# A change to a kernel

A Trainium2 kernel in raw Bass for eight cores. Each change is traced through the code before it is run; then its result is given, and at the end why.

## The inputs

From the reference program:

~~~python
kernel_name = 'mk_macaron_d1_jaxref_4096_70c49c'
~~~

The reference program's inputs, by name, type and shape, before any split over the cores:

~~~text
L0_attn_x: float32 [2, 4096, 4096]
L0_attn_Wq: float32 [4096, 4096]
L0_attn_Wk: float32 [128, 4096]
L0_attn_Wv: float32 [128, 4096]
L0_attn_Wo: float32 [4096, 4096]
L0_ffn_W_base: float32 [4096, 4096]
L0_ffn_b_base: float32 [4096]
L0_ffn_W_router: float32 [8, 4096]
L0_ffn_A: float32 [8, 16, 4096]
L0_ffn_B: float32 [8, 4096, 16]
~~~

## The kernel

This version passes the check below. Parts that the changes do not touch are left out, as marked.

~~~python
import numpy as np
import concourse.bass as bass
import concourse.mybir as mybir
from concourse.bass_utils import run_bass_kernel_spmd
from contextlib import ExitStack
F32 = mybir.dt.float32
BF16 = mybir.dt.bfloat16
AX = mybir.AxisListType
ALU = mybir.AluOpType
ACT = mybir.ActivationFunctionType
D = 4096
NC = 32
# ... lines 13 to 17 left out
SCALE = 1.0 / float(np.sqrt(128.0))
EPS = 1e-5
AW = 56784
def resh(ap, shape):
    names = [chr(97 + i) for i in range(len(shape))]
    return ap.rearrange("p (" + " ".join(names) + ") -> p " + " ".join(names),
                        **{n: s for n, s in zip(names, shape)})
class Region:
    def __init__(self, t, off, words):
        self.t, self.off, self.end = t, off, off + words
    def f32(self, words, shape=None):
        o = self.off
        self.off += words
        assert self.off <= self.end, (self.off, self.end)
        ap = self.t[:, o:o + words]
        return resh(ap, shape) if shape else ap
    def bf16(self, n, shape=None):
        ap = self.f32((n + 1) // 2).bitcast(BF16)
        return resh(ap, shape) if shape else ap
    def sub(self, words):
        o = self.off
        self.off += words
        assert self.off <= self.end, (self.off, self.end)
        return Region(self.t, o, words)
    def again(self):
        return Region(self.t, self.off, self.end - self.off)
# ... lines 44 to 50 stand in the diff
    wo_h = dt("wo", [NC, 128, D])
    wk_h = dt("wk", [128, D])
    wv_h = dt("wv", [128, D])
    wa_h = dt("wa", [128, D])
    wr_h = dt("wr", [128, NC * 8])
# ... lines 56 to 68 left out
    PS = E(nc.psum_tensor("PS", [128, 4096], F32))
    bank = lambda b: PS[:, b * 512:(b + 1) * 512]
    bankh = lambda b: PS[:, b * 512:(b + 1) * 512].bitcast(BF16)
    tk = lambda t: slice(t * 512, (t + 1) * 512)
    root = Region(arena, 0, AW)
    cst = root.sub(1488)
    XCR = [root.sub(8192) for _ in range(3)]
    OR = root.sub(16384)
    WR = [root.sub(2048) for _ in range(3)]
    SGR = root.sub(4096)
    KVR = root.sub(4096)
    xc = [r.again().bf16(NC * 512, (NC, 512)) for r in XCR]
    wring = [r.bf16(NC * 128, (NC, 128)) for r in WR]
    stg_r = SGR.again()
    stg = [stg_r.f32(2048) for _ in range(2)]
    idb = cst.bf16(128)
    onesb = cst.bf16(128)
    onesf = cst.f32(128)
    one1 = cst.f32(1)
    eps1 = cst.f32(1)
    eps4 = cst.f32(1)
    bh = cst.f32(NC)
# ... lines 91 to 93 left out
    eyef = cst.f32(128)
# ... lines 95 to 98 left out
    msk = cst.f32(32, (4, 8))
    m1 = cst.f32(4)
    m2 = cst.f32(4)
    dm = cst.f32(4)
    p1 = cst.f32(4)
# ... lines 104 to 130 stand in the diff
    OT = OR.again().bf16(2 * H * 512, (2, H, 512))
    x1r = XCR[1].again()
    f2 = dict(ar=x1r.bf16(NC * 136, (NC, 136)), bb=x1r.bf16(D),
              xs=[x1r.f32(512) for _ in range(4)], tmp=[x1r.f32(512) for _ in range(2)],
              hw=x1r.bf16(OWN))
    kv2 = KVR.again()
    f2.update(acc1=kv2.f32(1024), acc2=kv2.f32(1024), sqs=[kv2.f32(512) for _ in range(2)],
              rh=kv2.f32(1024))
    FF = {"f1": f1, "wo": f2, "f2": f2}
# ... lines 140 to 152 left out
    x2v = XCR[2].again().f32(8192)
    xbuf = [KVR.again().f32(4096), x2v[:, 0:4096], x2v[:, 4096:8192], SGR.again().f32(4096)]
    up0 = XCR[0].again().f32(8192)
    x2s = [up0[:, 4096 + k * 1024:4096 + (k + 1) * 1024] for k in range(4)]
    x2s += [x2v[:, k * 1024:(k + 1) * 1024] for k in range(8)]
# ... lines 158 to 170 stand in the diff
    C = {n: 0 for n in NAMES}
    def up(name, key, by=1):
        C[name] += by
        T[name, key] = C[name]
        return S[name], by
# ... lines 176 to 182 stand in the diff
    HALF = {key: m for m, key in enumerate(halves)}
    def half_src(key):
        k, hf = key
        cols = slice(hf * 2048, (hf + 1) * 2048)
        if k in ("wa", "wa2"):
# ... lines 188 to 201 left out
    def half_dst(key):
        k, hf = key
# ... lines 204 to 221 left out
    EV = [("f1",) + p for p in order1] + [("wo",) + p for p in ordero] + [("f2",) + p for p in order2]
# ... lines 223 to 232 left out
    for of in range(32):
        tile_last[of] = ("mk", ("f1", of, 2 if of < 29 else 1))
        tile_last[TO + of] = ("mout", ("wo", of, 1))
        tile_last[TF + of] = ("mk", ("f2", of, 1))
    tile_last[TK] = ("mkv", (1, 0))
# ... lines 238 to 248 stand in the diff
    for n in range(48):
        x1_after.append([])
        while nx < 48 and nx - (8 if nx < 36 else 4) <= n:
            x1_after[n].append(nx)
            nx += 1
# ... lines 254 to 286 left out
    def sync(sy):
        sy.dma_start(out=eyef, in_=eye_h).then_inc(*up("cst", 0, 16))
        sy.dma_start(out=bh, in_=bb_h).then_inc(*up("cst", 1, 16))
        sy.dma_start(out=vmf, in_=vm_h).then_inc(*up("cst", 2, 16))
        sy.dma_start(out=a01, in_=a01_h).then_inc(*up("cst", 3, 16))
        sy.dma_start(out=rst, in_=wr_h).then_inc(*up("cst", 4, 16))
        def half(*key):
            m = HALF[key]
# ... lines 295 to 313 stand in the diff
            stage, of, t = EV[n]
            k = n % 4
            if stage == "wo" and n - 96 < 4:
                sy.wait_ge(*at("mq", NU - 1))
            elif n >= 4:
                sy.wait_ge(*at("st%d" % k, n - 4))
                before, before_of, _ = EV[n - 4]
                if before != "f2":
                    sy.wait_ge(*at("sq", n - 4))
                    if before_of < 29:
                        sy.wait_ge(*at("acc", ("a1", n - 4)))
            if stage == "f2":
                m = EN["wo", of, t]
                sy.wait_ge(*at("st%d" % (m % 4), m))
            src = {"f1": xr_h, "wo": x1h, "f2": x2h}[stage]
            sy.dma_start(out=FF[stage]["xs"][k], in_=src[t, of]).then_inc(*up("xs%d" % k, n, 16))
        def x1_load(n):
            t, c = x1_seq[n]
            k = x1_slot[n]
            earlier = [j for j in range(n) if x1_slot[j] == k]
            if earlier:
                sy.wait_ge(*at(c1(earlier[-1]), earlier[-1]))
            for of in (c, c + 1):
                m = EN["f1", of, t]
# ... lines 338 to 374 stand in the diff
        tile(4)
        tile(5)
        n = 13
        for of in range(3, 29):
            if of + 3 < 32:
                tile(of + 3)
            for t in range(3):
                residual(n)
# ... lines 383 to 405 left out
        def table(t, j, earlier):
            sy.wait_ge(*at("mk", ("f1", 31, 1)))
            if earlier is not None:
                sy.wait_ge(*at("tables", (earlier, 1)))
            sy.dma_start(out=csr[2 * j], in_=cos_h[t]).then_inc(*up("cs%d" % j, (t, 0), 16))
            sy.dma_start(out=csr[2 * j + 1], in_=sin_h[t]).then_inc(*up("cs%d" % j, (t, 1), 16))
# ... lines 412 to 426 left out
        def x2_load(n):
            t, c = x2_seq[n]
            k = x2_slot[n]
            if n >= 20:
                sy.wait_ge(*at(c2(n - 8), n - 8))
# ... lines 432 to 452 left out
        for of in range(1, 29):
# ... lines 454 to 501 left out
        for of in range(3, 32):
            if of > 3 and of + 3 < 32:
                tile(TF + of + 3)
            for t in range(2):
                if (of, t) != (3, 0):
                    residual(n)
                    n += 1
            if of == 3:
                tile(TF + 6)
# ... lines 511 to 525 stand in the diff
            f = FF[stage]
            xs = f["xs"][n % 4]
            dst = {"f1": x1h, "wo": x2h, "f2": out_h}[stage]
            q.wait_ge(*at("evac", n))
            q.dma_start(out=dst[t, of], in_=xs).then_inc(*up("st%d" % (n % 4), n, 16))
            if sums:
                a1 = f["acc1"][:, tk(t)]
                a2 = f["acc2"][:, tk(t)]
                if (stage, t) in last_sum:
                    q.wait_ge(*at("acc", ("a2", last_sum[stage, t])))
                q.tensor_tensor(a1, a1, xs, ALU.add).then_inc(*up("acc", ("a1", n)))
# ... lines 537 to 554 stand in the diff
        def center1(first, count):
            for n in range(first, first + count):
                if n % 4 == 3:
                    t, c = x1_seq[n]
                    q.wait_ge(*at("rg%d" % x1_slot[n], n))
                    q.wait_ge(*at("meanback", ("f1", t)))
                    q.wait_ge(*at("mk", ("f1", 31, t)))
                    q.tensor_tensor(xc[t][:, c:c + 2, :], resh(ring4[x1_slot[n]], (2, 512)),
                                    f1["acc1"][:, tk(t)].unsqueeze(1).broadcast_to([128, 2, 512]),
                                    ALU.subtract).then_inc(*up("c1p", n))
# ... lines 565 to 580 left out
        for u in range(NU):
# ... lines 582 to 584 left out
            q.tensor_tensor(qrb[u % 2], rt1[u % 2], rt2[u % 2], ALU.add).then_inc(*up("qadd", u))
        q.wait_ge(*at("acczero", "wo"))
        q.drain()
        store("wo", 0, 0)
        store("wo", 0, 1)
        for of in range(1, 29):
            for t in range(2):
                store("wo", of, t)
        def center2(first, count):
            for n in range(first, first + count):
                if n % 4 == 3:
# ... lines 596 to 604 left out
                    q.tensor_tensor(xc3[t][:, c:c + 2, :], resh(x2s[x2_slot[n]], (2, 512)),
                                    f2["acc1"][:, tk(t)].unsqueeze(1).broadcast_to([128, 2, 512]),
                                    ALU.subtract).then_inc(*up("c2p", n))
# ... lines 608 to 617 left out
        for of, t in order2:
# ... lines 619 to 621 left out
    def scalar(a):
        def cast(*key, parts=1, behind=None):
            m = HALF[key]
            k, hf = key
            if behind is not None:
                a.wait_ge(*behind)
            a.wait_ge(*at("stg%d" % (m % 2), m))
            if not isinstance(k, str) and k >= 3 and hf == 0:
                a.wait_ge(*at(*tile_last[k - 3]))
            src, dst = resh(stg[m % 2], (16, 128)), half_dst(key)
            n = 16 // parts
            for j in range(parts - 1):
                a.activation(dst[:, j * n:(j + 1) * n, :], src[:, j * n:(j + 1) * n, :], ACT.Copy)
            a.activation(dst[:, 16 - n:16, :], src[:, 16 - n:16, :], ACT.Copy).then_inc(*up("cast", m))
# ... lines 636 to 663 stand in the diff
        def sq(stage, of, t):
            n = EN[stage, of, t]
            f = FF[stage]
            a.wait_ge(*at("evac", n))
            if stage == "wo" and n - 96 < 2:
                a.wait_ge(*at("acczero", "wo"))
            elif n >= 2:
                a.wait_ge(*at("acc", ("a2", n - 2)))
            a.activation(f["sqs"][n % 2], f["xs"][n % 4], ACT.Square).then_inc(*up("sq", n))
        def late(stage, of, t):
# ... lines 674 to 676 left out
            a.wait_ge(*at("evac", n))
            ps, po, pt = EV[n - 2]
            if po < 29:
                a.wait_ge(*at("acc", ("a2", n - 2)))
            else:
                a.wait_ge(*at("mstat", (ps, pt, po - 29)))
            a.activation(s[:, 0:512], f["xs"][n % 4], ACT.Copy)
            a.activation(s[:, 512:1024], f["xs"][n % 4], ACT.Square).then_inc(*up("sq", n))
        def stat(stage, t, mb):
            f = FF[stage]
# ... lines 687 to 727 stand in the diff
            for t in range(3):
                sq("f1", of, t)
        tile(31)
        late("f1", 29, 2)
# ... lines 732 to 744 left out
        def rs1(t):
            a2 = f1["acc2"][:, tk(t)]
            a.wait_ge(*at("varback", ("f1", t)))
            a.activation(a2, a2, ACT.Ln, bias=eps1, scale=1.0).then_inc(*up("ln", ("f1", t)))
            a.wait_ge(*at("ln", ("f1", t)))
            a.activation(a2, a2, ACT.Exp, scale=-0.5).then_inc(*up("rs1", t))
# ... lines 751 to 755 left out
        def ocopy(u):
# ... lines 757 to 763 left out
            a.activation(OT[:, u % 2, u // 2, :], bankh(7)[:, 0:512], ACT.Copy).then_inc(*up("ocopy", u))
        def sigmoid(u, k):
# ... lines 766 to 768 left out
            a.activation(sgb[u % 2][:, k * 512:(k + 1) * 512], bank(sc_bank(u, k)), ACT.Sigmoid,
                         scale=SCALE).then_inc(*up("sig", (u, k)))
# ... lines 771 to 783 left out
        for of in range(1, 29):
# ... lines 785 to 809 left out
        def rs2(t):
            rh = f2["rh"][:, tk(t)]
            a.wait_ge(*at("varback", ("wo", t)))
            a.activation(rh, f2["acc2"][:, tk(t)], ACT.Ln, bias=eps4, scale=4.0).then_inc(*up("ln", ("wo", t)))
            a.wait_ge(*at("ln", ("wo", t)))
            a.activation(rh, rh, ACT.Exp, scale=-0.5).then_inc(*up("rs1", ("wo", t)))
# ... lines 816 to 824 left out
        for of in range(3, 30):
            if of > 3:
                tile(TF + of + 2)
            if of == 3:
                tile(TF + 5)
    def vector(v):
        v.memset(onesb, 1.0 / D)
# ... lines 832 to 852 stand in the diff
            v.wait_ge(*at("mlow", (stage, t, 3)))
            v.tensor_copy(ltm, arv[:, :, 128:136])
            v.drain()
            v.reduce_max(m1, ltm, axis=AX.X)
            v.drain()
            v.tensor_tensor(eq1, ltm, b8(m1), ALU.is_equal)
            v.drain()
            v.scalar_tensor_tensor(msk, eq1, -1e30, ltm, ALU.mult, ALU.add)
            v.drain()
# ... lines 862 to 871 stand in the diff
            v.drain()
            v.tensor_tensor(eq1, eq1, eq2, ALU.add)
            v.drain()
            h4 = resh(hwt, (4, 8, 16))
            if (stage, t) != ("f1", 0):
                v.wait_ge(*at("mhwt", (stage, t - 1) if t > 0 else ("f1", 2)))
            for p in range(3):
                v.tensor_tensor(h4[:, p], resh(arv[:, p, 0:128], (8, 16)),
                                eq1[:, p, :].unsqueeze(2).broadcast_to([128, 8, 16]), ALU.mult)
            v.tensor_tensor(h4[:, 3], resh(arv[:, 3, 0:128], (8, 16)),
                            eq1[:, 3, :].unsqueeze(2).broadcast_to([128, 8, 16]),
                            ALU.mult).then_inc(*up("hwt", (stage, t)))
        def evac(stage, of, t):
            key = (stage, of, t)
            n = EN[key]
            f = FF[stage]
            xs = f["xs"][n % 4]
            b = bank(bank_of(key))
            v.wait_ge(*at("mout", key))
# ... lines 891 to 898 stand in the diff
                v.scalar_tensor_tensor(xs, b, bh[:, of:of + 1], xs, ALU.add, ALU.add).then_inc(*up("evac", n))
        def varback(stage, t, sb):
            a2 = FF[stage]["acc2"][:, tk(t)]
# ... lines 902 to 920 stand in the diff
        def center1(first, count):
            for n in range(first, first + count):
                if n % 4 != 3:
                    t, c = x1_seq[n]
                    v.wait_ge(*at("rg%d" % x1_slot[n], n))
                    if n % 16 == 0:
                        v.wait_ge(*at("meanback", ("f1", t)))
                        v.wait_ge(*at("mk", ("f1", 31, t)))
                    v.tensor_tensor(xc[t][:, c:c + 2, :], resh(ring4[x1_slot[n]], (2, 512)),
                                    bank(MB[t][0]).unsqueeze(1).broadcast_to([128, 2, 512]),
                                    ALU.subtract).then_inc(*up("c1v", n))
# ... lines 932 to 948 left out
        def tables(t, j):
            a2 = f1["acc2"][:, tk(t)]
            v.wait_ge(*at("cs%d" % j, (t, 1)))
            v.wait_ge(*at("rs1", t))
            v.tensor_tensor(tab[t][0], csr[2 * j], a2, ALU.mult)
            v.tensor_tensor(tab[t][1], csr[2 * j + 1], a2, ALU.mult).then_inc(*up("tables", (t, 1)))
            v.drain()
# ... lines 956 to 959 left out
        def keys(t):
# ... lines 961 to 964 left out
            rotate(bank(kv_bank[t][0]), tab[t], f1["tmp"][0], f1["tmp"][1]).then_inc(*up("kvhalf", (t, 0)))
            v.drain()
            v.tensor_tensor(krb[:, tk(t)], f1["tmp"][0], f1["tmp"][1], ALU.add).then_inc(*up("krope", t))
        def values(t):
            j = t % 2
            v.wait_ge(*at("mkv", (t, 1)))
            if t == 2:
                v.wait_ge(*at("mstat", ("f1", 1, 2)))
# ... lines 973 to 1008 left out
        def combine(u, p):
# ... lines 1010 to 1031 left out
            v.scalar_tensor_tensor(ob, U[:, 260:388], sm[:, 5:6], r2,
                                   ALU.mult, ALU.add).then_inc(*up("comb", (u, p)))
# ... lines 1034 to 1041 left out
        v.memset(f2["acc2"], 0.0).then_inc(*up("acczero", "wo"))
        for of, t in ordero[:58]:
            evac("wo", of, t)
        def center2(first, count):
            for n in range(first, first + count):
                if n % 4 != 3:
# ... lines 1048 to 1055 left out
                    v.tensor_tensor(xc3[t][:, c:c + 2, :], resh(x2s[x2_slot[n]], (2, 512)),
                                    bank(MB2[t][0]).unsqueeze(1).broadcast_to([128, 2, 512]),
                                    ALU.subtract).then_inc(*up("c2v", n))
# ... lines 1059 to 1074 left out
        for of in range(3):
            evac("f2", of, 0)
        gating("f2", 1)
        for of, t in order2[3:]:
            evac("f2", of, t)
    def tensor(t_):
        pe = t_
        def weights(k, c):
            if c == 0:
# ... lines 1084 to 1105 stand in the diff
                    pe.wait_ge(*at("hwcopy", ("f1", t - 1)))
                if t > 0 and p == 2:
                    pe.wait_ge(*at("hwt", ("f1", t - 1)))
            else:
                if t == 0 and p == 0:
                    pe.wait_ge(*at("cast", HALF[("bs2", 1)]))
                    pe.wait_ge(*at("varback", ("wo", 0)))
                if t == 0 and p == 2:
                    pe.wait_ge(*at("varback", ("wo", 1)))
                if t == 1 and p == 0:
                    pe.wait_ge(*at("hwcopy", ("f2", 0)))
# ... lines 1117 to 1147 stand in the diff
                pe.transpose(bankh(4)[:, p * 128:(p + 1) * 128], hwt[:, p * 128:(p + 1) * 128], idb)
            pe.transpose(bankh(4)[:, 384:512], hwt[:, 384:512], idb).then_inc(*up("mhwt", (stage, t)))
        def products(key, xct, k, between=None, stop=False, last=True):
            w = wring[k % 3]
            b = bank(bank_of(key))
            prior = before_in_bank(key)
            if prior is not None:
                pe.wait_ge(*at("evac", EN[prior]))
            for c in range(NC):
                weights(k, c)
                mm = pe.matmul(b, w[:, c, :], xct[:, c, :], start=(c == 0), stop=(stop and c == NC - 1))
                if c == NC - 1:
                    mm.then_inc(*up("mout" if stop else "mk", key))
                if between is not None:
                    between(c)
        def bias(key):
            stage, of, t = key
            f = FF[stage]
            if of < 3:
                pe.wait_ge(*at("hwcopy", (stage, t)))
            pe.matmul(bank(bank_of(key)), f["bb"][:, of * 128:(of + 1) * 128], f["hw"][:, tk(t)], start=False,
                      stop=True).then_inc(*up("mout", key))
        def stat(stage, t, n, mb, sb):
            f = FF[stage]
            if n == 0:
                last = EN[stage, 28, t]
                pe.wait_ge(*at("acc", ("a2", last)))
                pe.matmul(bank(mb), onesf, f["acc1"][:, tk(t)], start=True, stop=False)
                pe.matmul(bank(sb), onesf, f["acc2"][:, tk(t)], start=True, stop=False)
            m = EN[stage, 29 + n, t]
            s = f["sqs"][m % 2].bitcast(BF16)
            pe.wait_ge(*at("sq", m))
# ... lines 1180 to 1209 stand in the diff
                bias(("f1", of, t))
        def stat1(t, n):
# ... lines 1212 to 1219 stand in the diff
            return between
        def stat11(c):
            if c == 18:
                pe.wait_ge(*at("c1v", 14))
                pe.wait_ge(*at("varback", ("f1", 2)))
                stat("f1", 1, 0, *MB[1])
        def group1(of, t, between=None):
# ... lines 1227 to 1237 left out
        def keyval(t, which, between=None):
# ... lines 1239 to 1241 left out
            if (t, which) == (2, 0):
                pe.wait_ge(*at("evac", EN["f1", 30, 0]))
            if (t, which) == (2, 1):
                pe.wait_ge(*at("evac", EN["f1", 29, 1]))
            if (t, which) == (0, 0):
                pe.wait_ge(*at("evac", EN["f1", 30, 1]))
            if (t, which) == (0, 1):
                pe.wait_ge(*at("evac", EN["f1", 31, 1]))
# ... lines 1250 to 1283 left out
        def queries(u, between=None):
            h, hf = u // 2, u % 2
# ... lines 1286 to 1362 left out
        def last_head(t):
            pe.wait_ge(*at("ocopy", NU - 2 + t))
            pe.matmul(bank(t), wring[TO % 3][:, 31, :], OT[:, t, 31, :], start=False,
                      stop=True).then_inc(*up("mout", ("wo", 0, t)))
# ... lines 1367 to 1378 left out
        for of in range(1, 29):
# ... lines 1380 to 1399 left out
            return run
        def group2(of, t, between=None):
            products(("f2", of, t), xc3[t], TF + of, between)
        group2(0, 0, centred(0, stat2(1, 2)))
# ... lines 1404 to 1410 stand in the diff
        for of in range(3):
# ... lines 1412 to 1418 stand in the diff
        group2(3, 0)
        bias(("f2", 3, 0))
        for of in range(3):
            bias(("f2", of, 1))
        for of in range(3, 32):
# ... lines 1424 to 1453 left out
def kernel(L0_attn_x, L0_attn_Wq, L0_attn_Wk, L0_attn_Wv, L0_attn_Wo,
           L0_ffn_W_base, L0_ffn_b_base, L0_ffn_W_router, L0_ffn_A, L0_ffn_B):
    x = np.asarray(L0_attn_x, np.float32)
    B, S, _ = x.shape
    f = lambda a: np.asarray(a, np.float32)
    wr = f(L0_ffn_W_router)
    shared = dict(
        wb=_tiles(f(L0_ffn_W_base)),
        wq=_tiles(f(L0_attn_Wq)),
        wo=_tiles(f(L0_attn_Wo)),
        wk=_tiles(f(L0_attn_Wk))[0],
        wv=_tiles(f(L0_attn_Wv))[0],
        wa=_tiles(f(L0_ffn_A).reshape(128, D))[0],
        wr=np.ascontiguousarray(wr.reshape(8, NC, 128).transpose(2, 1, 0)).reshape(128, NC * 8),
        bs=np.ascontiguousarray(np.transpose(f(L0_ffn_B), (0, 2, 1)).reshape(128, D)),
# ... lines 1469 to 1474 left out
    for c in range(8):
# ... lines 1476 to 1482 left out
        xs = xe[perm]
# ... lines 1484 to 1492 left out
        for qch in range(8):
            a1[:, qch] = lin[np.arange(128) + (qch % 2) * 128]
        a0 = (np.float32(1.0) - a1).astype(np.float32)
        if qc == 0:
            a0[:, 0:2] = 0.0
# ... lines 1498 to 1504 stand in the diff
            a01=np.ascontiguousarray(np.stack([a0, a1], axis=2).reshape(128, 16)),
            vm=np.ascontiguousarray(np.broadcast_to(valid, (128, NKC))))
        in_maps.append(m)
    res = run_bass_kernel_spmd(nc, in_maps, core_ids=list(range(8)))
# ... lines 1509 to 1516 left out
~~~

## The check

Each version is built for the chip and then run in the instruction-level simulator with its race detector on. The run must end, and the outputs must be finite and agree with the reference within bounds. A version can fail by a data race, a semaphore race, a deadlock, NaN or inf, wrong values, a read of memory that it has not written, or a refusal by the build. The simulator fills memory that was never written with NaN and refuses most reads of bytes that still belong to an earlier tile.

## Change 1, to the kernel above

~~~diff
--- before.py
+++ after.py
@@ -44,7 +44,7 @@
 def program(T):
     nc = bass.Bass("TRN2", target_bir_lowering=False, dynamic_dma_scratch_size=2048)
     dt = lambda n, s, d=F32, k="ExternalInput": nc.dram_tensor(n, s, d, kind=k).ap()
-    xp_h = dt("xp", [12, 128, NC * 128])
+    xp_h = dt("xp", [12, 128, D])
     xr_h = dt("xr", [3, NC, 128, 512])
     wb_h = dt("wb", [NC, 128, D])
     wq_h = dt("wq", [NC, 128, D])
@@ -104,27 +104,28 @@
     p2 = cst.f32(4)
     rcol = cst.f32(4)
     hwt = cst.bf16(512)
-    msb = [cst.f32(128) for _ in range(2)]
+    stats = [cst.f32(48, (8, 6)) for _ in range(2)]
+    meanvar = [cst.f32(2) for _ in range(2)]
+    std = [cst.f32(1) for _ in range(2)]
+    rstd = [cst.f32(1) for _ in range(2)]
     o1 = OR.again()
     ring_r = o1.sub(4736)
     ring4 = [ring_r.again().f32(4096)[:, k * 1024:(k + 1) * 1024] for k in range(4)]
     ring4 += [KVR.again().f32(4096)[:, k * 1024:(k + 1) * 1024] for k in range(4)]
     f_ar = ring_r.bf16(NC * 136, (NC, 136))
-    f_sq = ring_r.bf16(NC * 128, (NC, 128))
-    f_hs = ring_r.f32(512)
+    xnt = [ring_r.bf16(D)]
     f1 = dict(ar=f_ar, acc1=o1.f32(1536), acc2=o1.f32(1536))
     bbr = o1.sub(2048)
     f1["bb"] = bbr.again().bf16(D)
     csr = [bbr.f32(512) for _ in range(4)]
     hwr = o1.sub(768)
     f1["hw"] = hwr.bf16(EXT)
-    rhr = o1.sub(1536)
-    f1["rh"] = rhr.again().f32(1536)
-    tabh = [rhr.f32(512) for _ in range(2)]
+    tpr = o1.sub(2048)
+    xnt.append(tpr.again().bf16(D))
+    tabh = [tpr.f32(512) for _ in range(2)]
+    f1["tmp"] = [tpr.f32(512) for _ in range(2)]
     xsr = o1.sub(2048)
     f1["xs"] = [xsr.f32(512) for _ in range(4)]
-    tmr = o1.sub(1024)
-    f1["tmp"] = [tmr.f32(512) for _ in range(2)]
     sqr = o1.sub(1024)
     f1["sqs"] = [sqr.again().f32(1024)[:, k * 512:(k + 1) * 512] for k in range(2)]
     vTb = [sqr.bf16(512) for _ in range(2)]
@@ -158,13 +159,13 @@
     upo = OR.again().f32(8192)
     x2s += [upo[:, k * 1024:(k + 1) * 1024] for k in range(8)]
     xc3 = [xc[0], xc[2]]
-    NAMES = ["cst", "setup", "idb", "router", "cast", "mean", "square", "sqrt", "pcopy", "hwcopy", "acczero",
-             "center", "rstd", "dmul", "gate", "hwt", "evac", "hsum", "acc",
-             "mmean", "mlow", "mvar", "mrcol", "mhwt", "mk", "mout", "mstat",
+    NAMES = ["cst", "setup", "cast", "rcopy", "pcopy", "hwcopy", "acczero",
+             "moments", "sqrt", "normed", "turned", "mturn", "dmul", "hwt", "evac", "acc",
+             "mlow", "mrcol", "mhwt", "mk", "mout", "mstat",
              "sq", "meanback", "varback", "ln", "rs1", "tables", "kvhalf", "krope", "vmul", "vdone",
              "mkv", "mvt", "c1v", "c1p", "mq", "rope", "qadd", "msc", "sig", "mav", "comb", "mtr", "ocopy",
              "c2v", "c2p"]
-    NAMES += ["stg%d" % k for k in range(2)] + ["xp%d" % k for k in range(4)]
+    NAMES += ["stg%d" % k for k in range(2)] + ["xa%d" % k for k in range(4)] + ["xb%d" % k for k in range(4)]
     NAMES += ["xs%d" % k for k in range(4)] + ["st%d" % k for k in range(4)]
     NAMES += ["rg%d" % k for k in range(8)] + ["ry%d" % k for k in range(20)] + ["cs%d" % k for k in range(2)]
     S = {n: E(nc.semaphore("s_" + n)) for n in NAMES}
@@ -176,7 +177,7 @@
     def at(name, key):
         return S[name], T.get((name, key), 1)
     TK, TV, TQ, TO, TF = 32, 33, 34, 66, 98
-    halves = [("wa", 0), ("wa", 1)] + [(k, hf) for k in range(3) for hf in range(2)] + [("bs", 0), ("bs", 1)]
+    halves = [(0, 0), (0, 1), (1, 0), (1, 1), ("wa", 0), ("wa", 1), (2, 0), (2, 1), ("bs", 0), ("bs", 1)]
     halves += [(k, hf) for k in range(3, TO + 7) for hf in range(2)] + [("wa2", 0), ("wa2", 1)]
     halves += [(TO + 7, 0), (TO + 7, 1), ("bs2", 0), ("bs2", 1)]
     halves += [(k, hf) for k in range(TO + 8, TF + 32) for hf in range(2)]
@@ -238,11 +239,7 @@
     tile_last[TV] = ("mkv", (1, 1))
     for h in range(H):
         tile_last[TQ + h] = ("mq", 2 * h + 1)
-    xslot = [i % 3 if i < 8 else (0, 3)[i % 2] for i in range(12)]
-    xp_after = {0: 3, 1: 4, 2: 5, 3: 6, 4: 7, 5: 9, 6: 8, 8: 10, 9: 11}
-    b6_seq = [("mean", i) for i in range(5)] + [("rc", 0)] + [("mean", i) for i in range(5, 9)]
-    b6_seq += [("rc", 1)] + [("mean", i) for i in range(9, 12)] + [("rc", 2), ("rc", 3), ("rc", 4)]
-    b6_before = dict(zip(b6_seq[1:], b6_seq))
+    xslot = [0, 1, 2, 0, 1, 2, 0, 1, 2, 0, 3, 0]
     x1_seq = [(t, c) for t in (2, 0, 1) for c in range(0, NC, 2)]
     x1_slot = [n % 8 if n < 32 else n % 4 for n in range(48)]
     x1_after, nx = [], 8
@@ -295,19 +292,20 @@
             if m >= 2:
                 sy.wait_ge(*at("cast", m - 2))
             if m in (10, 11):
-                sy.wait_ge(*at("center", 11))
+                sy.wait_ge(*at("normed", 10))
             sy.dma_start(out=stg[m % 2], in_=half_src(key)).then_inc(*up("stg%d" % (m % 2), m, 16))
         def tile(k):
             half(k, 0)
             half(k, 1)
         def piece(i):
             k = xslot[i]
-            if i == 9:
+            if i == 10:
                 sy.wait_ge(*at("cast", HALF[("bs", 1)]))
             earlier = [j for j in range(i) if xslot[j] == k]
             if earlier:
-                sy.wait_ge(*at("center", earlier[-1]))
-            sy.dma_start(out=xbuf[k], in_=xp_h[i]).then_inc(*up("xp%d" % k, i, 16))
+                sy.wait_ge(*at("normed", earlier[-1]))
+            sy.dma_start(out=xbuf[k][:, 0:2048], in_=xp_h[i][:, 0:2048]).then_inc(*up("xa%d" % k, i, 16))
+            sy.dma_start(out=xbuf[k][:, 2048:4096], in_=xp_h[i][:, 2048:4096]).then_inc(*up("xb%d" % k, i, 16))
         def residual(n):
             if n >= len(EV):
                 return
@@ -338,37 +336,31 @@
                 sy.wait_ge(*at("st%d" % (m % 4), m))
             if n < 8:
                 sy.wait_ge(*at("hwcopy", ("f1", 2)))
-                sy.wait_ge(*at("mvar", 11))
-                sy.wait_ge(*at("mmean", 11))
-                sy.wait_ge(*at("center", 10))
+                sy.wait_ge(*at("mturn", (10, 3)))
+                sy.wait_ge(*at("normed", 11))
             sy.dma_start(out=resh(ring4[k], (2, 512)), in_=x1h[t, c:c + 2].rearrange("c p n -> p c n")
                          ).then_inc(*up("rg%d" % k, n, 16))
         def x1_loads_behind(first, count):
             for n in range(first, first + count):
                 for m in x1_after[n]:
                     x1_load(m)
-        piece(0)
+        for i in range(4):
+            piece(i)
+        tile(0)
+        tile(1)
         half("wa", 0)
         half("wa", 1)
-        piece(1)
-        piece(2)
-        tile(0)
-        piece(3)
-        tile(1)
-        piece(4)
         tile(2)
-        piece(5)
+        for i in range(4, 8):
+            piece(i)
         half("bs", 0)
         half("bs", 1)
-        piece(6)
         for n in range(4):
             residual(n)
-        for i in (4, 5, 6):
-            piece(xp_after[i])
-        for n in range(4, 7):
-            residual(n)
-        for i in (8, 9):
-            piece(xp_after[i])
+        for i in range(8, 12):
+            piece(i)
+            if i > 8:
+                residual(i - 5)
         for n in range(7, 13):
             residual(n)
         tile(3)
@@ -511,15 +503,6 @@
     def gpsimd(q):
         q.wait_ge(*at("acczero", "f1"))
         q.drain()
-        def hsum(i):
-            x = xbuf[xslot[i]]
-            q.wait_ge(*at("xp%d" % xslot[i], i))
-            if i > 0:
-                q.wait_ge(*at("mmean", i - 1))
-            q.tensor_tensor(f_hs, x[:, 0:512], x[:, 512:1024], ALU.add).then_inc(*up("hsum", (i, 1)))
-            for k in range(2, 8):
-                q.wait_ge(*at("hsum", (i, k - 1)))
-                q.tensor_tensor(f_hs, f_hs, x[:, k * 512:(k + 1) * 512], ALU.add).then_inc(*up("hsum", (i, k)))
         last_sum = {}
         def store(stage, of, t, sums=True):
             n = EN[stage, of, t]
@@ -537,18 +520,9 @@
                 q.wait_ge(*at("sq", n))
                 q.tensor_tensor(a2, a2, f["sqs"][n % 2], ALU.add).then_inc(*up("acc", ("a2", n)))
                 last_sum[stage, t] = n
-        for i in range(5):
-            hsum(i)
-        for i in (5, 6, 7):
-            hsum(i)
-        for of in range(3):
-            store("f1", of, 0)
-        for i in (8, 9, 10, 11):
-            hsum(i)
-        for of in range(3):
-            store("f1", of, 1)
-        for of in range(3):
-            store("f1", of, 2)
+        for t in range(3):
+            for of in range(3):
+                store("f1", of, t)
         for of in range(3, 29):
             for t in range(3):
                 store("f1", of, t)
@@ -636,28 +610,23 @@
         def tile(k, parts=1):
             cast(k, 0, parts=parts)
             cast(k, 1, parts=parts)
-        def mean(i):
-            a.wait_ge(*at("mmean", i))
-            if i >= 2:
-                a.wait_ge(*at("center", i - 2))
-            a.activation(msb[i % 2], bank(6)[:, 0:128], ACT.Copy).then_inc(*up("mean", ("mean", i)))
-        def square(i):
+        def turned(i):
             t, p = i // 4, i % 4
-            a.wait_ge(*at("center", i))
-            if i > 0:
-                a.wait_ge(*at("mvar", i - 1))
-            a.activation(f_sq, xc[t][:, :, p * 128:(p + 1) * 128], ACT.Square).then_inc(*up("square", i))
+            a.wait_ge(*at("moments", i))
+            a.activation(std[i % 2], meanvar[i % 2][:, 1:2], ACT.Sqrt, bias=eps4, scale=4.0).then_inc(*up("sqrt", i))
+            for g in range(4):
+                a.wait_ge(*at("mturn", (i, g)))
+                a.activation(xc[t][:, 8 * g:8 * g + 8, p * 128:(p + 1) * 128],
+                             resh(bankh(6 + g % 2)[:, 0:1024], (8, 128)), ACT.Copy).then_inc(*up("turned", (i, g)))
         def gate(stage, t):
-            key = ("rc", t if stage == "f1" else 3 + t)
-            a.wait_ge(*at("mrcol", (stage, t)))
-            if key != ("rc", 0):
-                a.wait_ge(*at("hwt", b6_last_gate(stage, t)))
-            a.activation(rcol, bank(6)[:, 0:4], ACT.Copy).then_inc(*up("mean", key))
+            if stage == "f2":
+                a.wait_ge(*at("mrcol", t))
+                if t > 0:
+                    a.wait_ge(*at("hwt", (stage, t - 1)))
+                a.activation(rcol, bank(6)[:, 0:4], ACT.Copy).then_inc(*up("rcopy", t))
             a.wait_ge(*at("dmul", (stage, t)))
             a.activation(p1, dm, ACT.Sigmoid, scale=2.0)
             a.activation(p2, dm, ACT.Sigmoid, scale=-2.0).then_inc(*up("pcopy", (stage, t)))
-        def b6_last_gate(stage, t):
-            return (stage, t - 1) if t > 0 else ("f1", 2)
         def hwcopy(stage, t):
             a.wait_ge(*at("mhwt", (stage, t)))
             a.activation(FF[stage]["hw"][:, tk(t)], bankh(4)[:, 0:512], ACT.Copy).then_inc(*up("hwcopy", (stage, t)))
@@ -687,41 +656,36 @@
             a.wait_ge(*at("mstat", (stage, t, 2)))
             a.activation(f["acc1"][:, tk(t)], bank(mb), ACT.Copy)
             a.activation(f["acc2"][:, tk(t)], bank(mb), ACT.Square).then_inc(*up("meanback", (stage, t)))
+        for i in range(3):
+            turned(i)
+        cast(0, 0)
+        turned(3)
+        cast(0, 1)
+        tile(1)
         a.wait_ge(*at("cst", 4))
         a.activation(f1["ar"][:, :, 128:136], resh(rst, (NC, 8)), ACT.Copy)
         cast("wa", 0)
         cast("wa", 1)
-        tile(0)
-        mean(0)
-        for i in range(4):
-            mean(i + 1)
-            square(i)
-            if i == 0:
-                tile(1)
-            if i == 1:
-                tile(2)
-            if i == 2:
-                cast("bs", 0)
-                cast("bs", 1)
-        for t in range(3):
-            a.wait_ge(*at("mvar", 4 * t + 3))
-            if t == 0:
-                a.wait_ge(*at("setup", 0))
-            a.activation(f1["rh"][:, tk(t)], bank(7), ACT.Sqrt, bias=eps4, scale=4.0).then_inc(*up("sqrt", t))
-            gate("f1", t)
-            hwcopy("f1", t)
-            if t < 2:
-                for i in range(4 * t + 4, 4 * t + 7):
-                    mean(i + 1)
-                    square(i)
-            for of in range(3):
-                sq("f1", of, t)
-            if t < 2:
-                i = 4 * t + 7
-                if t == 0:
-                    mean(i + 1)
-                square(i)
+        tile(2)
+        gate("f1", 0)
+        hwcopy("f1", 0)
+        for i in range(4, 8):
+            turned(i)
+        cast("bs", 0)
+        cast("bs", 1)
+        for of in range(3):
+            sq("f1", of, 0)
+        gate("f1", 1)
+        hwcopy("f1", 1)
+        for of in range(3):
+            turned(8 + of)
+            sq("f1", of, 1)
+        turned(11)
         tile(3)
+        gate("f1", 2)
+        hwcopy("f1", 2)
+        for of in range(3):
+            sq("f1", of, 2)
         tile(4)
         for of in range(3, 29):
             tile(of + 2)
@@ -832,21 +796,32 @@
         v.memset(onesf, 1.0 / D)
         v.memset(one1, 1.0)
         v.memset(eps1, EPS)
-        v.memset(eps4, 4.0 * EPS).then_inc(*up("setup", 0))
+        v.memset(eps4, 4.0 * EPS)
         v.wait_ge(*at("cst", 4))
-        v.tensor_copy(idb, eyef)
+        v.tensor_copy(idb, eyef).then_inc(*up("setup", 1))
         v.tensor_copy(vmb, vmf)
         v.drain()
         v.tensor_scalar(bh, bh, 0.5, None, ALU.mult)
         v.memset(f1["acc1"], 0.0)
         v.memset(f1["acc2"], 0.0).then_inc(*up("acczero", "f1"))
-        def center(i):
-            t, p = i // 4, i % 4
-            v.wait_ge(*at("mean", ("mean", i)))
-            v.wait_ge(*at("xp%d" % xslot[i], i))
-            v.tensor_tensor(xc[t][:, :, p * 128:(p + 1) * 128], resh(xbuf[xslot[i]], (NC, 128)),
-                            msb[i % 2].unsqueeze(1).broadcast_to([128, NC, 128]),
-                            ALU.subtract).then_inc(*up("center", i))
+        def normalise(i):
+            j, k = i % 2, xslot[i]
+            x = xbuf[k]
+            for g in range(8):
+                if g == 0:
+                    v.wait_ge(*at("xa%d" % k, i))
+                if g == 4:
+                    v.wait_ge(*at("xb%d" % k, i))
+                v.bn_stats(stats[j][:, g, :], x[:, g * 512:(g + 1) * 512])
+            v.drain()
+            v.bn_aggr(meanvar[j], stats[j]).then_inc(*up("moments", i))
+            v.wait_ge(*at("sqrt", i))
+            v.reciprocal(rstd[j], std[j])
+            v.drain()
+            if i >= 2:
+                v.wait_ge(*at("mturn", (i - 2, 3)))
+            v.tensor_scalar(xnt[j], x, meanvar[j][:, 0:1], rstd[j], ALU.subtract,
+                            ALU.mult).then_inc(*up("normed", i))
         arv = resh(PS[:, 4 * 512:6 * 512], (4, 256))
         b8 = lambda x: x.unsqueeze(2).broadcast_to([128, 4, 8])
         def gating(stage, t):
@@ -862,10 +837,13 @@
             v.reduce_max(m2, msk, axis=AX.X)
             v.drain()
             v.tensor_tensor(eq2, msk, b8(m2), ALU.is_equal)
-            v.tensor_tensor(dm, m1, m2, ALU.subtract)
-            v.drain()
-            v.wait_ge(*at("mean", ("rc", t if stage == "f1" else 3 + t)))
-            v.tensor_tensor(dm, dm, rcol, ALU.mult).then_inc(*up("dmul", (stage, t)))
+            if stage == "f1":
+                v.tensor_tensor(dm, m1, m2, ALU.subtract).then_inc(*up("dmul", (stage, t)))
+            else:
+                v.tensor_tensor(dm, m1, m2, ALU.subtract)
+                v.drain()
+                v.wait_ge(*at("rcopy", t))
+                v.tensor_tensor(dm, dm, rcol, ALU.mult).then_inc(*up("dmul", (stage, t)))
             v.wait_ge(*at("pcopy", (stage, t)))
             v.scalar_tensor_tensor(eq1, eq1, 2.0, b8(p1), ALU.mult, ALU.mult)
             v.scalar_tensor_tensor(eq2, eq2, 2.0, b8(p2), ALU.mult, ALU.mult)
@@ -891,8 +869,10 @@
             v.wait_ge(*at("xs%d" % (n % 4), n))
             if stage == "wo":
                 v.tensor_tensor(xs, b, xs, ALU.add).then_inc(*up("evac", n))
+            elif stage == "f1":
+                v.scalar_tensor_tensor(xs, b, bh[:, of:of + 1], xs, ALU.add, ALU.add).then_inc(*up("evac", n))
             else:
-                if stage == "f2" and of == 0:
+                if of == 0:
                     v.wait_ge(*at("rs1", ("wo", t)))
                 v.tensor_tensor(b, b, f["rh"][:, tk(t)], ALU.mult)
                 v.drain()
@@ -902,19 +882,20 @@
             v.wait_ge(*at("meanback", (stage, t)))
             v.tensor_tensor(a2, bank(sb), a2, ALU.subtract).then_inc(*up("varback", (stage, t)))
         for i in range(4):
-            center(i)
-        for t in range(3):
-            rh = f1["rh"][:, tk(t)]
-            v.wait_ge(*at("sqrt", t))
-            v.reciprocal(rh, rh).then_inc(*up("rstd", t))
-            gating("f1", t)
-            if t < 2:
-                for i in range(4 * t + 4, 4 * t + 7):
-                    center(i)
-            for of in range(3):
-                evac("f1", of, t)
-            if t < 2:
-                center(4 * t + 7)
+            normalise(i)
+        gating("f1", 0)
+        for i in range(4, 8):
+            normalise(i)
+        for of in range(3):
+            evac("f1", of, 0)
+        normalise(8)
+        gating("f1", 1)
+        for of in range(3):
+            normalise(9 + of)
+            evac("f1", of, 1)
+        gating("f1", 2)
+        for of in range(3):
+            evac("f1", of, 2)
         for of in range(3, 29):
             for t in range(3):
                 evac("f1", of, t)
@@ -1084,22 +1065,28 @@
                 pe.wait_ge(*at("cast", HALF[(k, 0)]))
             if c == 16:
                 pe.wait_ge(*at("cast", HALF[(k, 1)]))
-        def mean(i):
-            pe.wait_ge(*at("hsum", (i, 7)))
+        def turn(i):
+            x = xnt[i % 2]
             if i == 0:
-                pe.wait_ge(*at("setup", 0))
-            else:
-                pe.wait_ge(*at("mean", b6_before[("mean", i)]))
-            for k in range(3):
-                pe.matmul(bank(6)[:, 0:128], onesf, f_hs[:, k * 128:(k + 1) * 128], start=(k == 0), stop=False)
-            pe.matmul(bank(6)[:, 0:128], onesf, f_hs[:, 384:512], start=False, stop=True).then_inc(*up("mmean", i))
+                pe.wait_ge(*at("setup", 1))
+            pe.wait_ge(*at("normed", i))
+            for g in range(4):
+                b = bankh(6 + g % 2)
+                if g >= 2:
+                    pe.wait_ge(*at("turned", (i, g - 2)))
+                elif i > 0:
+                    pe.wait_ge(*at("turned", (i - 1, g + 2)))
+                for c in range(7):
+                    pe.transpose(b[:, c * 128:(c + 1) * 128], x[:, (8 * g + c) * 128:(8 * g + c + 1) * 128], idb)
+                pe.transpose(b[:, 896:1024], x[:, (8 * g + 7) * 128:(8 * g + 8) * 128],
+                             idb).then_inc(*up("mturn", (i, g)))
         def lowrank(stage, xct, t, p):
             b, o = 4 + p // 2, (p % 2) * 256
             dst = bank(b)[:, o:o + 136]
             ar = FF[stage]["ar"]
             cols = slice(p * 128, (p + 1) * 128)
             if stage == "f1":
-                pe.wait_ge(*at("center", 4 * t + p))
+                pe.wait_ge(*at("turned", (4 * t + p, 3)))
                 if t == 0 and p == 0:
                     pe.wait_ge(*at("cast", HALF[("wa", 1)]))
                 if t > 0 and p == 0:
@@ -1117,31 +1104,15 @@
             for c in range(NC - 1):
                 pe.matmul(dst, xct[:, c, cols], ar[:, c, :], start=(c == 0), stop=False)
             pe.matmul(dst, xct[:, 31, cols], ar[:, 31, :], start=False, stop=True).then_inc(*up("mlow", (stage, t, p)))
-        def variance(i):
-            t, p = i // 4, i % 4
-            dst = bank(7)[:, p * 128:(p + 1) * 128]
-            pe.wait_ge(*at("square", i))
-            if p == 0 and t > 0:
-                pe.wait_ge(*at("sqrt", t - 1))
-            for c in range(NC - 1):
-                pe.matmul(dst, onesb, f_sq[:, c, :], start=(c == 0), stop=False)
-            pe.matmul(dst, onesb, f_sq[:, 31, :], start=False, stop=True).then_inc(*up("mvar", i))
-        def work(i):
-            lowrank("f1", xc[i // 4], i // 4, i % 4)
-            variance(i)
-        def rcolumn(stage, t):
-            rh = FF[stage]["rh"][:, tk(t)]
-            if stage == "f1":
-                pe.wait_ge(*at("rstd", t))
-                pe.wait_ge(*at("mean", b6_before[("rc", t)]))
-            else:
-                pe.wait_ge(*at("rs1", ("wo", t)))
-                if t == 1:
-                    pe.wait_ge(*at("mean", ("rc", 3)))
+        def rcolumn(t):
+            rh = f2["rh"][:, tk(t)]
+            pe.wait_ge(*at("rs1", ("wo", t)))
+            if t == 1:
+                pe.wait_ge(*at("rcopy", 0))
             for p in range(3):
                 pe.matmul(bank(6)[:, p:p + 1], rh[0:1, p * 128:(p + 1) * 128], one1[0:1, 0:1], start=True, stop=True)
             pe.matmul(bank(6)[:, 3:4], rh[0:1, 384:512], one1[0:1, 0:1], start=True,
-                      stop=True).then_inc(*up("mrcol", (stage, t)))
+                      stop=True).then_inc(*up("mrcol", t))
         def gtrans(stage, t):
             pe.wait_ge(*at("hwt", (stage, t)))
             for p in range(3):
@@ -1180,30 +1151,39 @@
             pe.matmul(bank(mb), onesb, s[:, 0:512], start=False, stop=(n == 2))
             pe.matmul(bank(sb), onesb, s[:, 512:1024], start=False,
                       stop=(n == 2)).then_inc(*up("mstat", (stage, t, n)))
-        mean(0)
+        def lowranks(t):
+            for p in range(4):
+                lowrank("f1", xc[t], t, p)
         for i in range(4):
-            mean(i + 1)
-            work(i)
-        for t in range(3):
-            rcolumn("f1", t)
-            gtrans("f1", t)
-            for of in range(3):
-                if of == 0:
-                    pe.wait_ge(*at("center", 4 * t + 3))
-                    if t == 0:
-                        pe.wait_ge(*at("cast", HALF[("bs", 1)]))
-                products(("f1", of, t), xc[t], of)
-                if t < 2:
-                    i = 4 * t + 4 + of
-                    mean(i + 1)
-                    work(i)
-            for of in range(3):
-                bias(("f1", of, t))
-            if t < 2:
-                i = 4 * t + 7
-                if t == 0:
-                    mean(i + 1)
-                work(i)
+            turn(i)
+        pe.wait_ge(*at("turned", (3, 3)))
+        products(("f1", 0, 0), xc[0], 0)
+        products(("f1", 1, 0), xc[0], 1)
+        lowranks(0)
+        products(("f1", 2, 0), xc[0], 2)
+        gtrans("f1", 0)
+        for i in range(4, 8):
+            turn(i)
+        lowranks(1)
+        pe.wait_ge(*at("cast", HALF[("bs", 1)]))
+        for of in range(3):
+            bias(("f1", of, 0))
+        products(("f1", 0, 1), xc[1], 0)
+        gtrans("f1", 1)
+        bias(("f1", 0, 1))
+        turn(8)
+        for of in (1, 2):
+            products(("f1", of, 1), xc[1], of)
+            bias(("f1", of, 1))
+            turn(8 + of)
+        turn(11)
+        lowranks(2)
+        products(("f1", 0, 2), xc[2], 0)
+        gtrans("f1", 2)
+        bias(("f1", 0, 2))
+        for of in (1, 2):
+            products(("f1", of, 2), xc[2], of)
+            bias(("f1", of, 2))
         for of in range(3, 29):
             for t in range(3):
                 products(("f1", of, t), xc[t], of)
@@ -1212,8 +1192,7 @@
             def between(c):
                 if c == 18:
                     if n == 0 and t == 2:
-                        pe.wait_ge(*at("mean", ("rc", 2)))
-                        pe.wait_ge(*at("sqrt", 2))
+                        pe.wait_ge(*at("turned", (11, 3)))
                         pe.wait_ge(*at("hwcopy", ("f1", 2)))
                         pe.wait_ge(*at("hwt", ("f1", 2)))
                     stat("f1", t, n, *MB[t])
@@ -1404,7 +1383,7 @@
         for p in range(4):
             lowrank("f2", xc3[0], 0, p)
         group2(1, 0)
-        rcolumn("f2", 0)
+        rcolumn(0)
         group2(2, 0)
         gtrans("f2", 0)
         group2(0, 1, centred(1))
@@ -1412,7 +1391,7 @@
             bias(("f2", of, 0))
         for p in range(4):
             lowrank("f2", xc3[1], 1, p)
-        rcolumn("f2", 1)
+        rcolumn(1)
         group2(1, 1)
         group2(2, 1)
         gtrans("f2", 1)
@@ -1498,7 +1477,7 @@
             a1[:, 0:2] = 1.0
         m = dict(shared)
         m.update(
-            xp=np.ascontiguousarray(xs.reshape(12, 128, NC, 128).transpose(0, 3, 2, 1)).reshape(12, 128, NC * 128),
+            xp=np.ascontiguousarray(xs.reshape(12, 128, D)),
             xr=np.ascontiguousarray(xs.reshape(3, 512, NC, 128).transpose(0, 2, 3, 1)),
             cosx=np.ascontiguousarray(cos.T.reshape(128, 3, 512).transpose(1, 0, 2)),
             sinx=np.ascontiguousarray(s2.reshape(128, 3, 512).transpose(1, 0, 2)),
~~~

### Trace

1. Hunks in order.
 - `xp_h` becomes `[12,128,D]`, holding tokens on partitions.
 - cst: `msb` goes; `stats`, `meanvar`, `std`, `rstd` arrive. In OR, `f_sq`, `f_hs`, `f1["rh"]` go; `xnt` (two buffers) arrives; `tabh` and `tmp` move into `tpr`.
 - NAMES: `mean`, `square`, `center`, `hsum` and others leave; `moments`, `normed`, `turned`, `mturn`, `rcopy`, `xa*`, `xb*` arrive.
 - `halves` and `xslot` are reordered. `half` and `piece` now wait on `normed`, and each piece is two DMAs.
 - `x1_load` waits are replaced and the sync order rewritten.
 - gpsimd loses `hsum`. scalar gets `turned` and a new f1 `gate`. vector gets `normalise`. f1 `evac` no longer multiplies by `rh`.
 - tensor gets `turn` (banks 6 and 7) and loses mean and variance. `rcolumn` is f2 only. The host packing of `xp` changes.

2. Space. cst drops 256 words and gains 96+4+2+2=104. OR: 4736+1536+1536+2048+768+2048+2048+1024=15744 of 16384. Inside `ring_r`, `f_ar` takes 2176 words and `xnt[0]` 2048, so 4224 of 4736. `tpr` takes 2048 either way (`xnt[1]`, or four 512s). It fits.

3. Arithmetic. `Sqrt, bias=eps4, scale=4.0` gives 2·sqrt(var+eps), so `rstd` is half the inverse deviation and xc holds half the normalised x. The old f1 path multiplied by the same half factor in `evac`. The f1 gate uses `dm` with `scale=2.0`, which restores the full logits without `rcol`. The low-rank path keeps its `2.0 * p1`. The values agree on paper, and the transpose of chunk c lands in `xc[t][:, c, tokens]` as the old host layout did.

4. Is `xbuf` overwritten too early? Slots 1 and 2 lie in XCR[2], which is `xc[2]`. `turned(8)` writes there only after `mturn (8,g)`, which follows `normed 8`; pieces 9, 10, 11 use slots 0, 3, 0. Slot 3 is the staging pair: `piece(10)` waits for the cast of `("bs",1)` (m=9), and m=10, 11 wait on `normed 10`. Both directions are ordered.

5. Are `xnt`, `meanvar` and `std` guarded? `normalise(i)` waits `mturn (i-2,3)` before writing `xnt[j]`. `meanvar[j]` of i+2 comes after vector has waited `sqrt` i. `std[j]` is rewritten after `moments` i+2, issued behind the reciprocal of i. `rstd[j]` is drained before use. PE writes bank 6/7 for group g after `turned` of the group two earlier, including across pieces through `turned (i-1, g+2)`.

6. Is `eps4` ready now that the `setup 0` wait is gone? `turned(0)` waits `moments 0`, raised by a later vector instruction behind a drain. `idb` is covered by `setup 1`. Closed.

7. First trips by engine order.
 - vector `normalise(0)`: `moments`=1, then waits `sqrt`≥1. scalar's first call, `turned(0)`, raises it.
 - PE `turn(0)` follows `normed 0`. The same holds for 1 to 3.
 - sync: piece 3 waits `normed 0`; tile 1, wa and tile 2 wait on casts that scalar issues in m order 0..7.
 - vector `gating("f1",0)` needs `mlow (f1,0,3)`; PE reaches it after two products. scalar is then at `gate("f1",0)`, takes `dmul`, gives `pcopy`. This trip runs.

8. Middle trip, pieces 4 to 7. vector runs `normalise(4)`; scalar, after `hwcopy("f1",0)`, runs `turned(4)`. The `hwcopy` needs `mhwt`, which PE gives after `products(("f1",2,0))` and `gtrans`. Piece 7 waits `normed 4`, met. `sqrt` stands at 8 after `turned(7)`. scalar then casts bs and runs three `sq`; PE runs `bias` for the t=0 tiles; vector evacuates them. Residuals 0..3 are loaded after bs. All advance.

9. Next on vector is `normalise(8)`, then `gating("f1", 1)`. Next on scalar is `gate("f1", 1)`, `hwcopy("f1", 1)`, and only then `turned(8 + of)`. Do these two orders fit?
 - vector in `normalise(8)`: `bn_aggr` raises `moments` to 9, then `v.wait_ge(*at("sqrt", i))` needs `sqrt`≥9.
 - The only increment of `sqrt` is in `turned(i)`, `.then_inc(*up("sqrt", i))`; the ninth is `turned(8)`.
 - scalar, before `turned(8)`, sits in `gate("f1",1)` at `a.wait_ge(*at("dmul", (stage, t)))`.
 - `dmul` for `("f1",1)` is raised by `v.tensor_tensor(dm, m1, m2, ALU.subtract).then_inc(*up("dmul", (stage, t)))` inside `gating("f1",1)`, behind `normalise(8)` on vector.
 So vector waits for scalar's `turned(8)`, and scalar waits for vector's `gating("f1",1)`.

10. Could something release it? `gate` for f1 skips the `rcol` block and goes straight to the `dmul` wait. After `gating("f1",0)`, `dmul` is 1 and the key `("f1",1)` needs 2. `sqrt` is 8 and needs 9. Each engine here follows its own program order, and no other engine increments either semaphore. For t=0 the order was consistent (`turned(3)` before `gate` 0, `normalise(3)` before `gating` 0); for t=1 it is crossed.

11. Remaining places. Could scalar stop earlier, at `sq`? `sq` waits `evac` 0..2, which vector issues before `normalise(8)`, and gpsimd's `acc` follows. No. sync gets past piece 8 (`normed 5`), piece 9 (`normed 6`), residual 4 and piece 10, then stalls at piece 11 on `normed 9`. PE stalls in `gtrans("f1",1)` on `hwt`. These are consequences of the same cycle.

12. Does a race or refusal come before this? Before step 9 the new accesses were ordered in steps 4 to 6. bn operands are fp32 SBUF in 512-wide chunks; the Trainium skill does not state a limit for them. `lowrank` 1 waits `hwcopy` 0 before reusing bank 4. Nothing else shows.

13. Forecast: the crossed order of `normalise(8)`/`gating("f1",1)` against `gate("f1",1)`/`turned(8)` is certain on every schedule, so the run stops with vector on `sqrt` and scalar on `dmul`. A deadlock is expected.

Verdict before the run: it deadlocks (chance of passing: 3 in 100).

### Result

The version deadlocked.

~~~text
DeadlockException: Deadlock detected!
simulate(): machine quiescent with 5 timeline(s) still parked — deadlock:
  Core 0: DVE waits for ACT, ACT waits for DVE.
  Core 0: DVE is stuck at I-6028 (EventSemaphore, just before kernel.py:819): s_sqrt (Sem108) is 8 and must be >= 9. ACT I-3272 (Activation, kernel.py:616) would add 1, but comes 6 instructions after I-3266, where ACT is stuck; 3 more instructions would add to it.
  Core 0: ACT is stuck at I-3266 (EventSemaphore, just before kernel.py:628): s_dmul (Sem112) is 1 and must be >= 2. DVE I-6045 (TensorTensor, kernel.py:841) would add 1, but comes 17 instructions after I-6028, where DVE is stuck; 3 more instructions would add to it.
  Core 0: PE is stuck at I-11596 (EventSemaphore, just before kernel.py:1119): s_hwt (Sem113) is 1 and must be >= 2. DVE I-6056 (TensorTensor, kernel.py:859) would add 1, but comes 28 instructions after I-6028, where DVE is stuck; 3 more instructions would add to it.
  Core 0: PL is stuck at I-1856 (EventSemaphore, just before kernel.py:513): s_evac (Sem114) is 3 and must be >= 4. DVE I-6076 (TensorScalarPtr, kernel.py:873) would add 1, but comes 48 instructions after I-6028, where DVE is stuck; 220 more instructions would add to it.
  Core 0: SP is stuck at I-111 (EventSemaphore, just before kernel.py:307): s_normed (Sem109) is 8 and must be >= 10. DVE I-6032 (TensorScalarPtr, kernel.py:823) would add 1, but comes 4 instructions after I-6028, where DVE is stuck; 3 more instructions would add to it.
~~~

## Trying a fix

Step 9 found it: DVE holds at s_sqrt 8 of 9, ACT at s_dmul 1 of 2. Vector must gate first, since `turned(8)` needs PE past `gtrans("f1", 1)`. Same slip: `normalise(9 + of)` before `evac`; scalar `tile(3)` before the `sq` calls `residual(12)` awaits.

~~~diff
--- before.py
+++ after.py
@@ -682,9 +682,9 @@
             sq("f1", of, 1)
         turned(11)
-        tile(3)
         gate("f1", 2)
         hwcopy("f1", 2)
         for of in range(3):
             sq("f1", of, 2)
+        tile(3)
         tile(4)
         for of in range(3, 29):
@@ -889,9 +889,9 @@
         for of in range(3):
             evac("f1", of, 0)
+        gating("f1", 1)
         normalise(8)
-        gating("f1", 1)
         for of in range(3):
+            evac("f1", of, 1)
             normalise(9 + of)
-            evac("f1", of, 1)
         gating("f1", 2)
         for of in range(3):
~~~

Vector now gates, normalises piece 8, then alternates `evac` and `normalise`, matching scalar's `gate`, `turned`, `sq`. Scalar casts tile 3 only after the squares that sync's residuals await before loading it. No space or count changes. The risk is a race or wrong value later in the run that the deadlock hid, or a bank order in left-out lines; the printed guards make a pass likely. Chance of passing: 83 in 100.

The patched version passed the check.

The run confirms the order of the calls; it was not made on a chip. The patch cures the fault and keeps the change. It gives up `normalise(8)` ahead of the second gating, and the early cast of tile 3. "Vector must gate first" holds only while `Sqrt` stays inside `turned`: it waits on `moments` alone. No run tested either hunk alone, and the third crossing rests on numbering from left-out lines.

## Why change 1 failed

Two engines that hand semaphores to each other need call orders that agree; where each waits for an increment placed behind the other's wait, nothing can release them. The rule comes from the code and the message: no other engine raises either semaphore.

Before the change, ScalarE made the copy that `center(8)` needed, `mean(8)`, ahead of `gate("f1", 1)`, and VectorE called `center(8)` after `gating("f1", 1)`. ScalarE also cast tile 3 after the last `sq` of the opening tiles.

A chip would hang too; the Trainium skill's page on debugging hangs names unsatisfiable semaphore waits as a cause.

The trace in hindsight. Steps 9 and 10 decided it, and the message prints the same four numbers. Step 11's parked engines also match; it leaves out Pool, parked on the fourth `evac`. The trace did not look past the first cycle, so two later ones went unseen: ScalarE's `sq("f1", of, 1)` against VectorE's `normalise(9 + of)`, and the likely one between `residual(10)` and ScalarE's `tile(3)`. The failing run settled the order of the two engines; it did not settle the arithmetic of step 3. The patched version keeps that arithmetic and passed, so its values agree within the bounds. The bn operands doubted in step 12 were accepted already in the failing run, which reached `s_normed` 8, and the patched version keeps them too.

To carry over. When a change splits per-item work between two engines that hand semaphores back and forth, write both engines' call orders side by side at every trip, and check that no engine waits for an increment placed behind a call that itself waits for something the first engine raises only after its own wait; do this for the load queue too.
